# Gate and value bias matmuls of the BitLinear FFN: their order in the accumulation, their row groups, the bias row layout and the planner's bias dependencies

A Trainium2 kernel in raw Bass, reviewed for correctness before it was run.

## The reference

~~~python
import numpy as np
import jax
import jax.numpy as jnp
def _softmax(x, axis=-1):
    return jax.nn.softmax(x, axis=axis)
def _gelu(x):
    return jax.nn.gelu(x, approximate=True)
def _silu(x):
    return jax.nn.silu(x)
def _sigmoid(x):
    return jax.nn.sigmoid(x)
def _layernorm(x, axis=-1, eps=1e-05):
    m = jnp.mean(x, axis=axis, keepdims=True)
    v = jnp.var(x, axis=axis, keepdims=True)
    return (x - m) / jnp.sqrt(v + eps)
def _scatter_add(tgt, idx, src, axis=0):
    return tgt.at[idx].add(src)
def _segment_sum(src, seg, n):
    return jax.ops.segment_sum(src, seg, n)
kernel_name = 'mk_flamingo_gated_d2_seqx_r4_3c956f'
def setup_inputs(seed: int=0):
    np.random.seed(seed)
    _w = jnp.asarray
    def _rec_inputs():
        import jax
        import jax.numpy as jnp
        _rk = jax.random.key(seed)
        x = 4.136e-05 + 0.9999 * jax.random.normal(jax.random.fold_in(_rk, 1), (4, 512, 512), jnp.float32)
        _lenS = 512 - jax.random.randint(jax.random.fold_in(_rk, 7), (4,), 0, max(1, 512 // 4) + 1, jnp.int32)
        _lenS2 = 512 - jax.random.randint(jax.random.fold_in(_rk, 8), (4,), 0, max(1, 512 // 4) + 1, jnp.int32)
        _ctx_1024P = jax.random.normal(jax.random.fold_in(_rk, 11), (4, 16, 256), jnp.float32)
        _ctx_1024c = jax.random.dirichlet(jax.random.fold_in(_rk, 511), 0.3 * jnp.ones((16,), jnp.float32), (4, 512))
        _ctx_1024t = jnp.einsum('bsk,bkd->bsd', _ctx_1024c, _ctx_1024P)
        _ctx_1024t = _ctx_1024t * jax.lax.rsqrt(jnp.mean(jnp.square(_ctx_1024t)) + 1e-12) * 0.953939
        ctx_1024 = -0.000292821 + 1.00034 * (_ctx_1024t + 0.3 * jax.random.normal(jax.random.fold_in(_rk, 611), (4, 512, 256), jnp.float32))
        _g = jax.random.normal(jax.random.fold_in(_rk, 9001), (2, 2), jnp.float32)
        _g = jnp.sign(_g) * jnp.maximum(jnp.abs(_g), 1.0) + (_g == 0) * 1.0
        g_xattn = _g[0]
        g_ffn = _g[1]
        return (x, ctx_1024, g_xattn, g_ffn)
    x, ctx_1024, g_xattn, g_ffn = _rec_inputs()
    def _L0_xattn_setup():
        import jax, jax.numpy as jnp
        import numpy as np
        import math
        B, L, DM = (2, 512, 256)
        DS, DC, EXP = (16, 4, 2)
        DI = EXP * DM
        DR = math.ceil(DM / 16)
        DT_MIN, DT_MAX, DT_FLOOR = (0.001, 0.1, 0.0001)
        def _ssm_forward(hidden_states, z, in_proj_w, conv_w, conv_b, x_proj_w, dt_proj_w, dt_proj_b, A_log, D):
            b = hidden_states.shape[0]
            x = jnp.einsum('ed,bld->bel', in_proj_w, hidden_states)
            xp = jnp.pad(x, ((0, 0), (0, 0), (DC - 1, 0)))
            xc = jax.lax.conv_general_dilated(xp, conv_w[:, None, :], window_strides=(1,), padding='VALID', dimension_numbers=('NCH', 'OIH', 'NCH'), feature_group_count=DI)
            u = jax.nn.silu(xc + conv_b[None, :, None])
            x_dbl = jnp.einsum('ke,bel->bkl', x_proj_w, u)
            dt_lo = x_dbl[:, :DR]
            Bm = x_dbl[:, DR:DR + DS]
            Cm = x_dbl[:, DR + DS:]
            delta = jax.nn.softplus(jnp.einsum('er,brl->bel', dt_proj_w, dt_lo) + dt_proj_b[None, :, None])
            A = -jnp.exp(A_log)
            def step(state, xs):
                d_t, B_t, C_t, u_t = xs
                dA = jnp.exp(d_t[..., None] * A)
                state = state * dA + (d_t * u_t)[..., None] * B_t[:, None, :]
                y_t = jnp.einsum('ben,bn->be', state, C_t)
                return (state, y_t)
            xs = (jnp.moveaxis(delta, -1, 0), jnp.moveaxis(Bm, -1, 0), jnp.moveaxis(Cm, -1, 0), jnp.moveaxis(u, -1, 0))
            state0 = jnp.zeros((b, DI, DS), delta.dtype)
            _, ys = jax.lax.scan(step, state0, xs)
            y = jnp.moveaxis(ys, 0, -1)
            y = y + D[None, :, None] * u
            y = y * jax.nn.silu(z)
            return jnp.swapaxes(y, 1, 2)
        key = jax.random.key(seed)
        ks = jax.random.split(key, 8)
        hidden_states = jax.random.normal(ks[0], (B, L, DM), jnp.float32)
        z = jax.random.normal(ks[1], (B, DI, L), jnp.float32)
        in_proj_w = jax.random.normal(ks[2], (DI, DM), jnp.float32) * DM ** (-0.5)
        conv_w = jax.random.normal(ks[3], (DI, DC), jnp.float32) * DC ** (-0.5)
        conv_b = jnp.zeros((DI,), jnp.float32)
        x_proj_w = jax.random.normal(ks[4], (DR + 2 * DS, DI), jnp.float32) * DI ** (-0.5)
        dt_std = DR ** (-0.5)
        dt_proj_w = jax.random.uniform(ks[5], (DI, DR), jnp.float32, -dt_std, dt_std)
        dt = jnp.exp(jax.random.uniform(ks[6], (DI,), jnp.float32) * (math.log(DT_MAX) - math.log(DT_MIN)) + math.log(DT_MIN))
        dt = jnp.clip(dt, DT_FLOOR)
        dt_proj_b = dt + jnp.log(-jnp.expm1(-dt))
        A_log = jnp.log(jnp.broadcast_to(jnp.arange(1, DS + 1, dtype=jnp.float32), (DI, DS)))
        D = jnp.ones((DI,), jnp.float32)
        return dict(hidden_states=hidden_states, z=z, in_proj_w=in_proj_w, conv_w=conv_w, conv_b=conv_b, x_proj_w=x_proj_w, dt_proj_w=dt_proj_w, dt_proj_b=dt_proj_b, A_log=A_log, D=D)
    _L0_xattn_all = _L0_xattn_setup()
    _L0_xattn_in = {k: v for k, v in _L0_xattn_all.items() if k in ('in_proj_w', 'conv_w', 'conv_b', 'x_proj_w', 'dt_proj_w', 'dt_proj_b', 'A_log', 'D')}
    del _L0_xattn_all
    def _L0_ffn_setup():
        import jax, jax.numpy as jnp
        import numpy as np
        D_MODEL = 512
        HIDDEN = 4 * D_MODEL
        B, S = (2, 1024)
        def bit_linear(x, w, b):
            gamma_x = jnp.clip(jnp.max(jnp.abs(x), axis=-1, keepdims=True), 1e-05, None)
            scale_x = 127.0 / gamma_x
            x_dq = jnp.clip(jnp.round(x * scale_x), -128.0, 127.0) / scale_x
            x_ste = x + jax.lax.stop_gradient(x_dq - x)
            gamma_w = jnp.clip(jnp.mean(jnp.abs(w)), 1e-05, None)
            w_dq = jnp.clip(jnp.round(w / gamma_w), -1.0, 1.0) * gamma_w
            w_ste = w + jax.lax.stop_gradient(w_dq - w)
            return jnp.einsum('bsd,hd->bsh', x_ste, w_ste) + b
        key = jax.random.key(seed)
        ks = jax.random.split(key, 7)
        std = 0.02
        return {'x': jax.random.normal(ks[0], (B, S, D_MODEL), dtype=jnp.float32), 'gate_w': jax.random.normal(ks[1], (HIDDEN, D_MODEL), dtype=jnp.float32) * std, 'gate_b': jnp.zeros((HIDDEN,), dtype=jnp.float32), 'val_w': jax.random.normal(ks[2], (HIDDEN, D_MODEL), dtype=jnp.float32) * std, 'val_b': jnp.zeros((HIDDEN,), dtype=jnp.float32), 'out_w': jax.random.normal(ks[3], (D_MODEL, HIDDEN), dtype=jnp.float32) * std, 'out_b': jnp.zeros((D_MODEL,), dtype=jnp.float32)}
    _L0_ffn_all = _L0_ffn_setup()
    _L0_ffn_in = {k: v for k, v in _L0_ffn_all.items() if k in ('gate_w', 'gate_b', 'val_w', 'val_b', 'out_w', 'out_b')}
    del _L0_ffn_all
    def _L1_xattn_setup():
        import jax, jax.numpy as jnp
        import numpy as np
        EPS = 1e-05
        def rmsnorm(x, g, eps=EPS):
            var = jnp.mean(jnp.square(x), axis=-1, keepdims=True)
            return x * jax.lax.rsqrt(var + eps) * g
        key = jax.random.key(seed)
        ks = jax.random.split(key, 8)
        B, Sq, Skv = (2, 1024, 128)
        dim, cdim, H, D = (512, 256, 16, 128)
        inner = H * D
        s = lambda f: 1.0 / np.sqrt(f)
        return {'hidden_states': jax.random.normal(ks[0], (B, Sq, dim), jnp.float32), 'encoder_hidden_states': jax.random.normal(ks[1], (B, Skv, cdim), jnp.float32), 'Wq': jax.random.normal(ks[2], (dim, inner), jnp.float32) * s(dim), 'Wk': jax.random.normal(ks[3], (cdim, inner), jnp.float32) * s(cdim), 'Wv': jax.random.normal(ks[4], (cdim, inner), jnp.float32) * s(cdim), 'Wo': jax.random.normal(ks[5], (inner, dim), jnp.float32) * s(inner), 'gq': jnp.ones((D,), jnp.float32), 'gk': jnp.ones((D,), jnp.float32)}
    _L1_xattn_all = _L1_xattn_setup()
    _L1_xattn_in = {k: v for k, v in _L1_xattn_all.items() if k in ('Wq', 'Wk', 'Wv', 'Wo', 'gq', 'gk')}
    del _L1_xattn_all
    def _L1_ffn_setup():
        import jax, jax.numpy as jnp
        import numpy as np
        NUM_EXPERTS = 4
        key = jax.random.key(seed)
        k1, k2, k3 = jax.random.split(key, 3)
        B, N, H = (8, 512, 512)
        E = NUM_EXPERTS
        I = H * 4 // E
        x = jax.random.normal(k1, (B, N, H), dtype=jnp.float32)
        gate_up_proj = jax.random.normal(k2, (E, H, 2 * I), dtype=jnp.float32) * 0.02
        down_proj = jax.random.normal(k3, (E, I, H), dtype=jnp.float32) * 0.02
        return {'x': x, 'gate_up_proj': gate_up_proj, 'down_proj': down_proj}
    _L1_ffn_all = _L1_ffn_setup()
    _L1_ffn_in = {k: v for k, v in _L1_ffn_all.items() if k in ('gate_up_proj', 'down_proj')}
    del _L1_ffn_all
    return {'x': x, 'ctx_1024': ctx_1024, 'g_xattn': g_xattn, 'g_ffn': g_ffn, 'L0_xattn_in_proj_w': _L0_xattn_in['in_proj_w'], 'L0_xattn_conv_w': _L0_xattn_in['conv_w'], 'L0_xattn_conv_b': _L0_xattn_in['conv_b'], 'L0_xattn_x_proj_w': _L0_xattn_in['x_proj_w'], 'L0_xattn_dt_proj_w': _L0_xattn_in['dt_proj_w'], 'L0_xattn_dt_proj_b': _L0_xattn_in['dt_proj_b'], 'L0_xattn_A_log': _L0_xattn_in['A_log'], 'L0_xattn_D': _L0_xattn_in['D'], 'L0_ffn_gate_w': _L0_ffn_in['gate_w'], 'L0_ffn_gate_b': _L0_ffn_in['gate_b'], 'L0_ffn_val_w': _L0_ffn_in['val_w'], 'L0_ffn_val_b': _L0_ffn_in['val_b'], 'L0_ffn_out_w': _L0_ffn_in['out_w'], 'L0_ffn_out_b': _L0_ffn_in['out_b'], 'L1_xattn_Wq': _L1_xattn_in['Wq'], 'L1_xattn_Wk': _L1_xattn_in['Wk'], 'L1_xattn_Wv': _L1_xattn_in['Wv'], 'L1_xattn_Wo': _L1_xattn_in['Wo'], 'L1_xattn_gq': _L1_xattn_in['gq'], 'L1_xattn_gk': _L1_xattn_in['gk'], 'L1_ffn_gate_up_proj': _L1_ffn_in['gate_up_proj'], 'L1_ffn_down_proj': _L1_ffn_in['down_proj']}
def reference(x, ctx_1024, g_xattn, g_ffn, L0_xattn_in_proj_w, L0_xattn_conv_w, L0_xattn_conv_b, L0_xattn_x_proj_w, L0_xattn_dt_proj_w, L0_xattn_dt_proj_b, L0_xattn_A_log, L0_xattn_D, L0_ffn_gate_w, L0_ffn_gate_b, L0_ffn_val_w, L0_ffn_val_b, L0_ffn_out_w, L0_ffn_out_b, L1_xattn_Wq, L1_xattn_Wk, L1_xattn_Wv, L1_xattn_Wo, L1_xattn_gq, L1_xattn_gk, L1_ffn_gate_up_proj, L1_ffn_down_proj):
    import jax
    import jax.numpy as jnp
    def _L0_xattn_ref(hidden_states, z, in_proj_w, conv_w, conv_b, x_proj_w, dt_proj_w, dt_proj_b, A_log, D):
        import jax, jax.numpy as jnp
        import numpy as np
        import math
        B, L, DM = (2, 512, 256)
        DS, DC, EXP = (16, 4, 2)
        DI = EXP * DM
        DR = math.ceil(DM / 16)
        DT_MIN, DT_MAX, DT_FLOOR = (0.001, 0.1, 0.0001)
        def _ssm_forward(hidden_states, z, in_proj_w, conv_w, conv_b, x_proj_w, dt_proj_w, dt_proj_b, A_log, D):
            b = hidden_states.shape[0]
            x = jnp.einsum('ed,bld->bel', in_proj_w, hidden_states)
            xp = jnp.pad(x, ((0, 0), (0, 0), (DC - 1, 0)))
            xc = jax.lax.conv_general_dilated(xp, conv_w[:, None, :], window_strides=(1,), padding='VALID', dimension_numbers=('NCH', 'OIH', 'NCH'), feature_group_count=DI)
            u = jax.nn.silu(xc + conv_b[None, :, None])
            x_dbl = jnp.einsum('ke,bel->bkl', x_proj_w, u)
            dt_lo = x_dbl[:, :DR]
            Bm = x_dbl[:, DR:DR + DS]
            Cm = x_dbl[:, DR + DS:]
            delta = jax.nn.softplus(jnp.einsum('er,brl->bel', dt_proj_w, dt_lo) + dt_proj_b[None, :, None])
            A = -jnp.exp(A_log)
            def step(state, xs):
                d_t, B_t, C_t, u_t = xs
                dA = jnp.exp(d_t[..., None] * A)
                state = state * dA + (d_t * u_t)[..., None] * B_t[:, None, :]
                y_t = jnp.einsum('ben,bn->be', state, C_t)
                return (state, y_t)
            xs = (jnp.moveaxis(delta, -1, 0), jnp.moveaxis(Bm, -1, 0), jnp.moveaxis(Cm, -1, 0), jnp.moveaxis(u, -1, 0))
            state0 = jnp.zeros((b, DI, DS), delta.dtype)
            _, ys = jax.lax.scan(step, state0, xs)
            y = jnp.moveaxis(ys, 0, -1)
            y = y + D[None, :, None] * u
            y = y * jax.nn.silu(z)
            return jnp.swapaxes(y, 1, 2)
        return _ssm_forward(hidden_states, z, in_proj_w, conv_w, conv_b, x_proj_w, dt_proj_w, dt_proj_b, A_log, D)
    def _L0_ffn_ref(x, gate_w, gate_b, val_w, val_b, out_w, out_b):
        import jax, jax.numpy as jnp
        import numpy as np
        D_MODEL = 512
        HIDDEN = 4 * D_MODEL
        B, S = (2, 1024)
        def bit_linear(x, w, b):
            gamma_x = jnp.clip(jnp.max(jnp.abs(x), axis=-1, keepdims=True), 1e-05, None)
            scale_x = 127.0 / gamma_x
            x_dq = jnp.clip(jnp.round(x * scale_x), -128.0, 127.0) / scale_x
            x_ste = x + jax.lax.stop_gradient(x_dq - x)
            gamma_w = jnp.clip(jnp.mean(jnp.abs(w)), 1e-05, None)
            w_dq = jnp.clip(jnp.round(w / gamma_w), -1.0, 1.0) * gamma_w
            w_ste = w + jax.lax.stop_gradient(w_dq - w)
            return jnp.einsum('bsd,hd->bsh', x_ste, w_ste) + b
        gate = jax.nn.silu(bit_linear(x, gate_w, gate_b))
        val = bit_linear(x, val_w, val_b)
        return bit_linear(gate * val, out_w, out_b)
    def _L1_xattn_ref(hidden_states, encoder_hidden_states, Wq, Wk, Wv, Wo, gq, gk):
        import jax, jax.numpy as jnp
        import numpy as np
        EPS = 1e-05
        def rmsnorm(x, g, eps=EPS):
            var = jnp.mean(jnp.square(x), axis=-1, keepdims=True)
            return x * jax.lax.rsqrt(var + eps) * g
        B, Sq, _ = hidden_states.shape
        Skv = encoder_hidden_states.shape[1]
        D = gq.shape[0]
        H = Wq.shape[1] // D
        scale = 1.0 / np.sqrt(D)
        q = (hidden_states @ Wq).reshape(B, Sq, H, D)
        k = (encoder_hidden_states @ Wk).reshape(B, Skv, H, D)
        v = (encoder_hidden_states @ Wv).reshape(B, Skv, H, D)
        q = rmsnorm(q, gq)
        k = rmsnorm(k, gk)
        scores = jnp.einsum('bqhd,bkhd->bhqk', q, k) * scale
        attn = jax.nn.softmax(scores, axis=-1)
        out = jnp.einsum('bhqk,bkhd->bqhd', attn, v)
        out = out.reshape(B, Sq, H * D)
        return out @ Wo
    def _L1_ffn_ref(x, gate_up_proj, down_proj):
        import jax, jax.numpy as jnp
        import numpy as np
        NUM_EXPERTS = 4
        B, N, H = x.shape
        E, _, two_I = gate_up_proj.shape
        I = two_I // 2
        G = N // E
        x4 = x.reshape(B, G, E, H)
        gu = jnp.einsum('bgeh,ehd->bged', x4, gate_up_proj)
        gate, up = (gu[..., :I], gu[..., I:])
        inter = jax.nn.silu(gate) * up
        out = jnp.einsum('bgei,eih->bgeh', inter, down_proj)
        return out.reshape(B, N, H)
    x = x + jnp.tanh(g_xattn[0]) * _L0_xattn_ref(ctx_1024, _layernorm(x, axis=-1), L0_xattn_in_proj_w, L0_xattn_conv_w, L0_xattn_conv_b, L0_xattn_x_proj_w, L0_xattn_dt_proj_w, L0_xattn_dt_proj_b, L0_xattn_A_log, L0_xattn_D)
    x = x + jnp.tanh(g_ffn[0]) * _L0_ffn_ref(_layernorm(x, axis=-1), L0_ffn_gate_w, L0_ffn_gate_b, L0_ffn_val_w, L0_ffn_val_b, L0_ffn_out_w, L0_ffn_out_b)
    x = x + jnp.tanh(g_xattn[1]) * _L1_xattn_ref(_layernorm(x, axis=-1), ctx_1024, L1_xattn_Wq, L1_xattn_Wk, L1_xattn_Wv, L1_xattn_Wo, L1_xattn_gq, L1_xattn_gk)
    x = x + jnp.tanh(g_ffn[1]) * _L1_ffn_ref(_layernorm(x, axis=-1), L1_ffn_gate_up_proj, L1_ffn_down_proj)
    return x
_drawn_inputs = setup_inputs
def setup_inputs(seed=0):
    import zlib
    import numpy as np
    out = dict(_drawn_inputs(seed))
    spreads = {'g_ffn': (-1.0, 0.6),
     'L0_xattn_conv_b': (0.0, 0.307),
     'L0_xattn_D': (1.0, 0.2),
     'L0_ffn_gate_b': (0.0, 0.8),
     'L0_ffn_val_b': (0.0, 0.8),
     'L0_ffn_out_b': (0.0, 0.1),
     'L1_xattn_gq': (1.0, 0.2),
     'L1_xattn_gk': (1.0, 0.2)}
    factors = {'L0_xattn_dt_proj_w': 7.329, 'L0_xattn_dt_proj_b': 3.221}
    for name, (base, spread) in spreads.items():
        noise = np.random.default_rng([zlib.crc32(name.encode()), seed]).standard_normal(out[name].shape)
        drawn = base * np.exp(spread * noise) if base else spread * noise
        out[name] = jnp.asarray(drawn.astype(out[name].dtype))
    for name, factor in factors.items():
        out[name] = (out[name] * factor).astype(out[name].dtype)
    return out
~~~

## The kernel before

This version passed the check below.

Parts that the change does not touch are left out, as marked.

~~~python
import concourse.bass as bass
from concourse import mybir
from contextlib import ExitStack
F32 = mybir.dt.float32
BF16 = mybir.dt.bfloat16
FP8 = mybir.dt.float8e4
ALU = mybir.AluOpType
ACT = mybir.ActivationFunctionType
AXX = mybir.AxisListType.X
NB, L, DX, DC = 4, 512, 512, 256
NS = 16
HID = 2048
NH, HD = 16, 128
GH = 4
NJ = NB * NH
NE, IE = 4, 512
MAGIC = 12582912.0
EPS = 1e-5
NST = 3
NKS = 3
NWO = 4
UW = 27744
SEMS = """
# ... lines 24 to 44 left out
QUANT = []
# ... lines 46 to 49 left out
MAMBA = [("conv", t) for t in range(4)] + [("silu", 0), ("xp", 0), ("dt", 0), ("exp", 0), ("one", 0)]
# ... lines 51 to 66 left out
FFN = ffn_order()
XT = [("st", t) for t in range(4)] + [("hn", t) for t in range(4)] + [("xt", t) for t in range(4)]
LBANK = {}
# ... lines 70 to 86 left out
KV = [(b, q, k, i) for b in range(NB) for q in range(4) for k, i in
      [("k", 0), ("k", 1), ("k", 2), ("k", 3), ("v", 0), ("v", 1), ("n", 0), ("v", 2), ("nv", 0), ("v", 3)] + ([("r", 0)] if q == 3 else [])]
ATTN = [x for j in range(2) for x in [("q", j, k) for k in range(4)] + [("nq", j, 0)][:1 - j]]
# ... lines 90 to 104 left out
ABANK = {}
# ... lines 106 to 113 left out
EXP = [("ln", 0, 0)] + [("turn", 0, b) for b in range(3)]
for ex in range(NE):
    EXP += [("gu", ex, i) for i in range(len(expert_cols(ex)))] + [("next", ex, 0)] + [("dn", ex, b) for b in range(NB)]
ENGINES = ("PE", "DVE", "ACT", "POOL", "SP", "DMA")
def mamba(b):
# ... lines 119 to 122 left out
    for kind, i in MAMBA:
        if kind == "conv":
            part((kind, i), [("PE", 1.75), ("ACT", 0.6), ("DVE", 2.9)], *([(b - 1, "yt", 3)] if b else []))
        elif kind in ("silu", "xp", "dt", "exp", "one"):
            does, last = {"silu": ([("ACT", 3.6)], ("conv", 3)), "xp": ([("PE", 3.4), ("ACT", 0.6)], ("silu", 0)), "dt": ([("PE", 3.4), ("ACT", 2.5)], ("xp", 0)),
                          "exp": ([("ACT", 3.2)], ("dt", 0)), "one": ([("DVE", 1.2), ("ACT", 3.2)], ("exp", 0))}[kind]
            part((kind, i), does, last)
        elif kind == "soft":
            part((kind, i), [("DVE", 1.3)], ("one", 0), *([(0, "put", 2, 3)] if b == 1 else []))
        elif kind == "init":
            part((kind, i), [("DVE", 1.8 if b else 0.3), ("ACT", 1.4)], ("soft", 7))
        elif kind == "mul":
            part((kind, i), [("DVE", 1.35)], *([(0, "out", i - 3)] if not b and i > 2 else []))
        elif kind == "scan":
            part((kind, i), [("DVE", 2.45), ("ACT", 1.4)], ("scan", i - 1) if i else ("init", 0))
        elif kind == "out":
            part((kind, i), [("DVE", 2.6)] if b else [("DVE", 1.3), ("PE", 1.75)])
        elif kind == "ln":
            part((kind, i), [("DVE", 1.0), ("POOL", 1.0)], *([(NB, "w", 4 * b - 5, 3)] if b > 1 else []))
        elif kind == "hn":
            part((kind, i), [("DVE", 0.6), ("ACT", 0.6)], ("ln", i), ("out", 31))
        elif kind == "gate":
            part((kind, i), [("DVE", 2.9 if b else 6.0)], ("hn", 3))
        elif kind == "yt":
            part((kind, i), [("PE", 0.5), ("DVE", 0.8)], ("gate", 0))
    return out
def forward(b):
    out = []
    def part(name, does, *needs, take=(), free=()):
        out.append(("F", does, [(b, *n) if isinstance(n[0], str) else n for n in needs], (b, *name), [LBANK[(b, *x)] for x in take], [LBANK[(b, *x)] for x in free]))
    for kind, t, k in FFN:
        name = (kind, t, k)
        if kind == "m":
            pair = [("g", t, k // 2), ("v", t, k // 2)]
            if k % 2:
                part(name, [("DVE", 1.6)], ("m", t, k - 1), free=pair)
            else:
                part(name, [("PE", 2.6), ("ACT", 0.7)], ("e", t, 2), take=pair)
        elif kind == "e":
            if k == 0:
                part(name, [("DVE", 1.0), ("POOL", 1.1)], ("yt", 3), *([] if b else [(0, "put", 2, 3)]))
            elif k == 1:
                part(name, [("DVE", 4.4)], ("e", t, 0))
            else:
                part(name, [("PE", 0.45), ("ACT", 0.7)], ("e", t, 1), take=[("e", t)], free=[("e", t)])
        elif k == 0:
            part(name, [("DVE", 5.4)], ("m", t, 7))
        elif k < 3:
            pair = [("ht", t, 2 * k - 2), ("ht", t, 2 * k - 1)]
            part(name, [("PE", 0.6), ("ACT", 1.2)], ("l", t, 0), take=pair, free=pair)
        elif k == 3:
            part(name, [("PE", 3.5)], ("l", t, 1), ("l", t, 2), take=[("o", t)])
        else:
            part(name, [("DVE", 0.8)], ("l", t, 3), free=[("o", t)])
    for kind, t in XT:
        if kind == "st":
            part(("xst", t), [("DVE", 1.0), ("POOL", 1.0)], ("l", t, 4))
        elif kind == "hn":
            part(("xhn", t), [("DVE", 0.6)], ("xst", t))
        else:
            part(("xxt", t), [("PE", 0.6), ("ACT", 0.7)], ("xhn", t), *([(NB, "q", NH * (b - 1) - 1, 3)] if b > 1 else []), take=[("xt", t)], free=[("xt", t)])
    return out
def weights():
    out = []
    for kind, w, c in QUANT:
        ring = [x for x in QUANT if x[0] != "bias"]
        n = ring.index((kind, w, c)) if kind != "bias" else 0
        needs = [(0, *ring[n - NST])] if n >= NST else []
        if kind == "abs":
            out.append(("Q", [("DMA", 5.0), ("ACT", 2.0)], needs, (0, kind, w, c), [], []))
        elif kind == "put":
            out.append(("Q", [("DMA", 5.0)] + ([] if c else [("DVE", 0.2), ("PE", 0.2)]) + [("DVE", 2.6 if c else 3.3), ("ACT", 2.0)], needs, (0, kind, w, c), [], []))
        else:
            out.append(("Q", [("ACT", 1.1), ("DVE", 2.4)] if c < 2 else [("DVE", 1.2)], [], (0, kind, w, c), [], []))
    return out
def keys():
    out, turn = [], -1
    for n, (b, q, kind, i) in enumerate(KV):
        does = {"k": [("PE", 1.75), ("ACT", 1.2)], "v": [("PE", 1.75), ("ACT", 0.6)], "n": [("PE", 3.7)], "nv": [("ACT", 0.25)] + ([("POOL", 11.4)] if q == 3 else []), "r": [("PE", 0.2), ("ACT", 0.3)]}[kind]
        turn += kind != "nv"
        needs = {"nv": [("K", n - 2)], "n": [("K", n - 3)], "r": [("K", n - 2)]}.get(kind, [])
        out.append(("K", does, needs, ("K", n), [] if kind == "nv" else [4 + turn % 2], [4 + (turn - 1) % 2] if kind == "nv" else [] if kind == "n" else [4 + turn % 2]))
    return out
def context():
    out = []
    for kind, j, k in ATTN:
        does = {"q": [("PE", 0.86)] + ([("ACT", 1.3)] if k == 3 else []), "nq": [("PE", 0.92), ("ACT", 0.3), ("POOL", 1.1)], "s": [("PE", 0.86), ("DVE", 0.9)], "ex": [("ACT", 0.95)],
                "rc": [("POOL", 5.4)], "t": [("PE", 0.56), ("ACT", 0.6)], "mix": [("PE", 3.45), ("ACT", 0.6)], "w": [("PE", 3.45), ("DVE", 0.8)]}[kind]
        needs = {"q": [(j // NH, "xxt", 3)] + ([] if j else [("K", len(KV) - 1)]), "nq": [(NB, "q", j, 3)], "s": [(NB, "nq", j, 0)] + ([(NB, "t", j - 2, 3)] if j > 1 else []), "ex": [(NB, "s", j, 3)], "rc": [(NB, "ex", j, 3)],
                 "t": [(NB, "rc", j, 0)] + ([(NB, "mix", j - 1, 0)] if j else []), "mix": [(NB, "t", j, 3)], "w": [(NB, "mix", GH * j + GH - 1, 0)]}[kind]
        bank = [ABANK[x] for x in [(kind, j, k)] if x in ABANK]
        out.append(("A", does, needs, (NB, kind, j, k), bank if kind != "q" or k == 0 else [], bank if kind != "q" or k == 3 else []))
    return out
def experts():
    out = []
    for kind, ex, p in EXP:
        does = {"ln": [("DVE", 3.0), ("POOL", 2.0), ("DVE", 1.8)], "turn": [("PE", 0.5), ("ACT", 0.6)], "gu": [("PE", 6.9), ("ACT", 0.6), ("DVE", 0.7)], "next": [("PE", 1.8), ("ACT", 2.4)], "dn": [("PE", 3.45), ("DVE", 0.8)]}[kind]
        if kind == "gu" and ex == 0:
            does = [("PE", 5.2 if p < 4 else 1.8), ("ACT", 0.5), ("DVE", 0.6)]
        needs = [(NB - 1, "xxt", 3), (NB, "w", 11, 3)] if kind == "ln" else [("E", 0)] if kind == "turn" else [("E", 3)] if kind == "gu" else [("E", len(out) - 1)]
        if (ex, p) != (0, 0) and kind != "turn" and not (ex == 0 and kind == "gu" and p < 4):
            needs.append((NB, "w", NJ // GH - 1, 3))
        out.append(("E", does, needs, ("E", len(out)), [], []))
    return out
FIRST = {"PE": "MFAQKE", "DVE": "AFMQKE", "ACT": "AFMQKE", "POOL": "AFMQKE", "DMA": "QMAFKE"}
def plan():
    streams = {"F": [x for b in range(NB) for x in forward(b)], "M": [x for b in range(NB) for x in mamba(b)],
               "Q": weights(), "K": keys(), "A": context(), "E": experts()}
    steps = {(s, e): [(i, k) for i, x in enumerate(parts) for k, (on, _) in enumerate(x[1]) if on == e] for s, parts in streams.items() for e in ENGINES}
    at = dict.fromkeys(steps, 0)
# ... lines 233 to 236 left out
    def tell(s, e, i):
        order[e] += [s] * (i + 1 - told[s, e])
        told[s, e] = max(told[s, e], i + 1)
    while True:
        best = None
        for (s, e), l in steps.items():
# ... lines 243 to 282 left out
def flamingo(nc, A, out):
    ctx = ExitStack()
    with ctx:
        def sb(name, shape, dt=F32):
            return ctx.enter_context(nc.sbuf_tensor("s_" + name, shape, dt))
        S = {n: ctx.enter_context(nc.semaphore(n)) for n in SEMS}
        bcd = nc.dram_tensor("bc_scratch", [NB, 2 * NS, L], F32, kind="Internal").ap()
        x3d = nc.dram_tensor("x3_scratch", [NB * L, DX], F32, kind="Internal").ap()
        brd = nc.dram_tensor("bias_scratch", [128, 1024], BF16, kind="Internal").ap()
        kTd = nc.dram_tensor("k_scratch", [NJ, 128, L], F32, kind="Internal").ap()
        Vd = nc.dram_tensor("v_scratch", [NJ, 128, L], F32, kind="Internal").ap()
        rkd = nc.dram_tensor("rk_scratch", [NJ, L], F32, kind="Internal").ap()
# ... lines 295 to 319 left out
        M = sb("M", [128, 5120])
# ... lines 321 to 324 left out
        U = sb("U", [128, UW])
        banks = [ctx.enter_context(nc.psum_tensor(f"p_{i}", [128, 512], F32)) for i in range(8)]
# ... lines 327 to 363 left out
        PT = U[:, 13312:15360].rearrange("p (t n) -> p t n", t=4)
        OT = [U[:, 15360 + 512 * i:15872 + 512 * i] for i in range(NWO)]
        wo = [U[:, 17408 + 512 * i:17920 + 512 * i] for i in range(NWO)]
        kT = [U[:, 19456 + 512 * i:19968 + 512 * i] for i in range(2)]
        V = [U[:, 20480 + 512 * i:20992 + 512 * i].rearrange("p (t n) -> p t n", t=4) for i in range(2)]
# ... lines 369 to 385 left out
        def ebank(i):
            return 6 + i % 2 if i < 12 else i % 8
        def tensor(e):
            freed = {}
            def pe_quant():
                for kind, w, c in QUANT:
                    if kind == "put" and c == 0:
                        e.wait_ge(S["p_set"], 8)
                        e.wait_ge(S["q_sum"], w + 1)
                        if 6 in freed:
                            e.wait_ge(*freed[6])
                        e.matmul(banks[6][:, 0:1], onesf, wab[:, 12 + w:13 + w], start=True, stop=True).then_inc(S["q_mm"], 1)
                        freed[6] = (S["q_thr"], w + 1)
                    yield
            def pe_mamba(b):
                c = bcs[0] if b else cT[0]
                for kind, i in MAMBA:
                    if kind == "conv":
                        if i == 0:
# ... lines 405 to 409 left out
                            e.wait_ge(S["d_ipw"], 16 * (b + 1))
                        bk = LBANK[b, "conv", i]
                        if bk in freed:
                            e.wait_ge(*freed[bk])
                        e.matmul(banks[bk][:], ipw[:, 0, i * 128:(i + 1) * 128], c[:, 0, :], start=True, stop=False)
                        e.matmul(banks[bk][:], ipw[:, 1, i * 128:(i + 1) * 128], c[:, 1, :], start=False, stop=True).then_inc(S["m_ip"], 1)
                        freed[bk] = (S["m_xs"], 4 * b + i + 1)
                    elif kind == "xp":
                        if b == 0:
                            e.wait_ge(S["d_const"], 80)
                        bk = LBANK[b, "xp", 0]
                        e.wait_ge(*freed[bk])
                        for k in range(4):
                            e.wait_ge(S["m_u"], 4 * b + k + 1)
                            ins = e.matmul(banks[bk][0:48, :], xpw[:, k, :], u[:, k, :], start=(k == 0), stop=(k == 3))
                        ins.then_inc(S["m_xp"], 1)
                        freed[bk] = (S["m_xd"], b + 1)
                    elif kind == "dt":
                        e.wait_ge(S["m_xd"], b + 1)
                        for t in range(4):
                            bk = LBANK[b, "dt", t]
                            e.wait_ge(*freed[bk])
                            e.matmul(banks[bk][:], dtw[:, t * 128:(t + 1) * 128], xd[0:16, :], start=True, stop=True).then_inc(S["m_dt"], 1)
                            freed[bk] = (S["m_re"], 4 * b + t + 1)
                    elif kind == "out" and b == 0:
                        n, g = divmod(i, 2)
                        w = two(slots(0)[1][i % 3])
                        e.wait_ge(S["m_c"], i + 1)
                        for t in range(2):
                            ins = e.matmul(banks[2 * g + t][:], identf[:], w[:, t, :], start=(n == 0), stop=(n == NS - 1))
                        ins.then_inc(S["m_y"], 1)
                        for bk in range(4):
                            freed[bk] = (S["m_g"], 4)
                    elif kind == "yt":
                        if i == 0:
                            e.wait_ge(S["m_g"], 4 * b + 4)
                        bk = LBANK[b, "yt", i]
                        e.wait_ge(*freed[bk])
                        for t in range(4):
                            ins = e.transpose(banks[bk][:, t * 128:(t + 1) * 128], M0[:, t, i * 128:(i + 1) * 128], identf[:])
                        ins.then_inc(S["m_yt"], 1)
                        freed[bk] = (S["m_x"], 4 * b + i + 1)
                    yield
            def product(t, bk, ch, wt, o):
                for k in range(4):
                    e.matmul(banks[bk][:], xT[t % 2][:, k, :], wt[:, k, ch * 512:(ch + 1) * 512], start=(k == 0), stop=False)
                r = slice(32 * ch, 32 * ch + 9)
                return e.matmul(banks[bk][:], xT[t % 2][r, 4, :], brow[r, o:o + 512], start=False, stop=True)
            def pe_ffn(b):
                for kind, t, k in FFN:
                    if kind == "e" and k == 2:
                        bk = LBANK[b, "e", t]
                        e.wait_ge(*freed[bk])
                        e.wait_ge(S["f_q"], 4 * b + t + 1)
                        sv = banks[bk][:, 0:320].bitcast(BF16)
                        for i in range(5):
                            ins = e.transpose(sv[:, i * 128:(i + 1) * 128], xb[:, i * 128:(i + 1) * 128], identb[:])
                        ins.then_inc(S["f_t"], 1)
                        freed[bk] = (S["f_x"], 4 * b + t + 1)
                    elif kind == "m" and k % 2 == 0:
                        ch, i = k // 2, 16 * b + 4 * t + k // 2
                        if k == 0:
                            e.wait_ge(S["f_x"], 4 * b + t + 1)
                            if t == 0 and b == 0:
                                e.wait_ge(S["d_brow"], 16)
                                e.wait_ge(S["q_put"], 12)
                        bk = LBANK[b, "g", t, ch]
                        e.wait_ge(*freed[bk])
                        product(t, bk, ch, wqg, 0).then_inc(S["f_g"], 1)
                        freed[bk] = (S["f_p"], i + 1)
                        bk = LBANK[b, "v", t, ch]
                        e.wait_ge(*freed[bk])
                        product(t, bk, ch, wqv, 512).then_inc(S["f_v"], 1)
                        freed[bk] = (S["f_h"], i + 1)
                    elif kind == "l" and k in (1, 2):
                        e.wait_ge(S["f_hq"], 4 * b + t + 1)
                        for k4 in (2 * k - 2, 2 * k - 1):
                            bk = LBANK[b, "ht", t, k4]
                            e.wait_ge(*freed[bk])
                            sv = banks[bk][:, 0:256].bitcast(BF16)
                            for i in range(4):
                                ins = e.transpose(sv[:, i * 128:(i + 1) * 128], hq[:, (4 * k4 + i) * 128:(4 * k4 + i + 1) * 128], identb[:])
                            ins.then_inc(S["f_ht"], 1)
                            freed[bk] = (S["f_hc"], 16 * b + 4 * t + k4 + 1)
                    elif kind == "l" and k == 3:
                        e.wait_ge(S["f_hc"], 16 * b + 4 * t + 4)
                        bk = LBANK[b, "o", t]
                        e.wait_ge(*freed[bk])
                        for i in range(16):
                            ins = e.matmul(banks[bk][:], hT[:, i, :], wqo[:, i, :], start=(i == 0), stop=(i == 15))
                        ins.then_inc(S["f_o"], 1)
                        freed[bk] = (S["f_y"], 4 * b + t + 1)
                    yield
            def pe_turn(b):
                for kind, t in XT:
                    if kind == "xt":
                        bk = LBANK[b, "xt", t]
                        e.wait_ge(*freed[bk])
                        e.wait_ge(S["x_hn"], 4 * b + t + 1)
                        for k in range(4):
                            ins = e.transpose(banks[bk][:, k * 128:(k + 1) * 128], ltmp[t][:, k * 128:(k + 1) * 128], identf[:])
                        ins.then_inc(S["x_t"], 1)
                        freed[bk] = (S["x_c"], 4 * b + t + 1)
                    yield
            def pe_keys():
                turn = 0
                for b, q, kind, i in KV:
                    if kind == "nv":
                        yield
                        continue
# ... lines 520 to 540 left out
                    elif kind == "n":
                        e.wait_ge(S["k_sq"], 4 * n + 4)
                        for h in range(4):
                            for t in range(4):
                                ins = e.matmul(banks[bk][:, 4 * h + t:4 * h + t + 1], ksq[h][:, t * 128:(t + 1) * 128], ones[:], start=True, stop=True)
                        ins.then_inc(S["k_n"], 1)
                        freed[bk] = (S["k_nv"], n + 1)
# ... lines 548 to 552 left out
            def pe_attn():
                for kind, j, k in ATTN:
# ... lines 555 to 572 left out
                    elif kind == "s":
                        if k == 0:
                            e.wait_ge(S["a_qc"], j + 1)
                            e.wait_ge(S[f"d_kt{j % 2}"], 16 * (j // 2 + 1))
                        e.matmul(banks[bk][:], qT[j % 3][:, k * 128:(k + 1) * 128], kT[j % 2], start=True, stop=True).then_inc(S["a_s"], 1)
                        freed[bk] = (S["a_mx"], 4 * j + k + 1)
                    elif kind == "t":
# ... lines 580 to 655 left out
        def vector(e):
# ... lines 657 to 670 left out
            def dve_quant():
                for kind, w, c in QUANT:
# ... lines 673 to 691 left out
                    elif kind == "bias":
                        if c < 2:
# ... lines 694 to 696 left out
                            else:
                                e.wait_ge(*v.now())
                                e.scalar_tensor_tensor(rows_, part, pick[:, 1:2], rows_, ALU.mult, ALU.add).then_inc(*v.up())
                            e.tensor_tensor(raw, raw, part, ALU.subtract).then_inc(S["q_raw"], 1)
                        else:
                            e.wait_ge(*v.now())
                            e.wait_ge(S["q_raw"], 4)
                            e.scalar_tensor_tensor(rows_, raw, pick[:, 2:3], rows_, ALU.mult, ALU.add).then_inc(S["q_row"], 1)
                    yield
            def dve_mamba(b):
                x = xr[b % 2]
                sa, sw, R = slots(b)
                for kind, i in MAMBA:
# ... lines 710 to 790 left out
                    elif kind == "yt":
                        e.wait_ge(S["m_yt"], 4 * b + i + 1)
                        e.scalar_tensor_tensor(x[:, i, :], banks[LBANK[b, "yt", i]][:], gts[:, 0:1], x[:, i, :], ALU.mult, ALU.add).then_inc(S["m_x"], 1)
                    yield
            def quant_row(src, amax, dst, sc, mul, last):
# ... lines 796 to 804 left out
            def dve_ffn(b):
                x = xr[b % 2]
                for kind, t, k in FFN:
# ... lines 808 to 812 left out
                    elif kind == "e" and k == 1:
# ... lines 814 to 817 left out
                        e.wait_ge(S["f_hn"], f + 1)
                        e.tensor_reduce(qt[:, 8:9], xn, AXX, ALU.max, apply_absolute_value=True).then_inc(*v.up())
                        e.wait_ge(*v.now())
                        if f:
# ... lines 822 to 839 left out
                    elif kind == "m" and k % 2 == 1:
                        ch, i = k // 2, 4 * f + k // 2
                        ti = tt[i % 2]
                        e.wait_ge(S["f_th"], i + 1)
                        e.scalar_tensor_tensor(ti, ti, 1.0, banks[LBANK[b, "g", t, ch]][:], ALU.add, ALU.mult).then_inc(S["f_p"], 1)
                        e.wait_ge(S["f_p"], i + 1)
                        e.wait_ge(S["f_sc"], f + 1)
                        e.wait_ge(S["f_v"], i + 1)
                        if ch == 0 and f:
                            e.wait_ge(S["f_hq"], f)
                            if t == 0:
                                e.wait_ge(S["x_t"], 4 * b)
                        e.scalar_tensor_tensor(h[:, ch * 512:(ch + 1) * 512], banks[LBANK[b, "v", t, ch]][:], qt[:, 13:14], ti, ALU.mult, ALU.mult).then_inc(S["f_h"], 1)
                    elif kind == "l" and k == 0:
                        e.wait_ge(S["f_h"], 4 * f + 4)
                        e.tensor_reduce(qt[:, 16:17], h, AXX, ALU.max, apply_absolute_value=True).then_inc(*v.up())
                        e.wait_ge(*v.now())
                        if f:
# ... lines 858 to 862 left out
                    elif kind == "l" and k == 4:
                        e.wait_ge(S["f_o"], f + 1)
                        e.wait_ge(S["f_ob"], f + 1)
                        e.wait_ge(*v.now())
                        e.scalar_tensor_tensor(xt, banks[LBANK[b, "o", t]][:], qt[:, 20:21], xt, ALU.mult, ALU.add).then_inc(S["f_y"], 1)
                    yield
            def dve_turn(b):
# ... lines 870 to 954 left out
        def scalar(e):
# ... lines 956 to 960 left out
            def act_quant():
                for kind, w, c in QUANT:
# ... lines 963 to 968 left out
                    elif kind == "put":
                        n, i = 8 * w + 4 + c, 4 * w + c
                        dst = (wqg, wqv)[w][:, c, :] if w < 2 else wqo[:, 4 * c:4 * c + 4, :].rearrange("p t h -> p (t h)")
                        e.wait_ge(S["q_rnd"], i + 1)
                        e.activation(dst, stg[n % NST], ACT.Copy, bias=-MAGIC, saturate=False).then_inc(S["q_put"], 1)
                    elif kind == "bias" and c < 2:
                        e.wait_ge(S["q_raw"], 2 + c)
                        e.copy(part, raw).then_inc(S["q_part"], 1)
                    yield
            def act_mamba(b):
# ... lines 979 to 986 left out
                for kind, i in MAMBA:
                    if kind == "conv":
                        if i == 0 and b:
                            e.wait_ge(S["m_x"], 4 * b)
                        e.wait_ge(S["m_ip"], 4 * b + i + 1)
                        e.copy(xs_[:, i, 3:515], banks[LBANK[b, "conv", i]][:]).then_inc(S["m_xs"], 1)
                    elif kind == "silu":
                        for t in range(4):
                            e.wait_ge(S["m_ac"], 4 * b + t + 1)
                            e.activation(u[:, t, :], ac[:, t, :], ACT.Silu).then_inc(S["m_u"], 1)
                    elif kind == "xp":
                        e.wait_ge(S["m_xp"], b + 1)
                        e.copy(xd, banks[LBANK[b, "xp", 0]][0:48, :]).then_inc(S["m_xd"], 1)
                    elif kind == "dt":
                        for t in range(4):
                            bk = LBANK[b, "dt", t]
                            e.wait_ge(S["m_dt"], 4 * b + t + 1)
                            e.activation(M0[:, t, :], banks[bk][:], ACT.Abs, bias=dtb[:, t:t + 1]).then_inc(*v.up())
                            e.activation(du[:, t, :], banks[bk][:], ACT.Relu, bias=dtb[:, t:t + 1]).then_inc(S["m_re"], 1)
                    elif kind == "exp":
                        e.wait_ge(*v.now())
# ... lines 1008 to 1024 left out
            def act_ffn(b):
                for kind, t, k in FFN:
                    f, qt = 4 * b + t, fq[:, 32 * t:32 * t + 32]
                    if kind == "e" and k == 2:
                        if f >= 2:
                            e.wait_ge(S["f_v"], 4 * (f - 1))
                        e.wait_ge(S["f_t"], f + 1)
                        e.copy(xT[t % 2].rearrange("p k t -> p (k t)"), banks[LBANK[b, "e", t]][:, 0:320].bitcast(BF16)).then_inc(S["f_x"], 1)
                    elif kind == "m" and k % 2 == 0:
                        i = 4 * f + k // 2
                        e.wait_ge(S["f_g"], i + 1)
                        if k == 0:
                            e.wait_ge(S["f_sc"], f + 1)
                        if i >= 2:
                            e.wait_ge(S["f_h"], i - 1)
                        e.activation(tt[i % 2], banks[LBANK[b, "g", t, k // 2]][:], ACT.Tanh, scale=qt[:, 12:13]).then_inc(S["f_th"], 1)
                    elif kind == "l" and k in (1, 2):
                        for k4 in (2 * k - 2, 2 * k - 1):
                            if k4 == 0 and f:
                                e.wait_ge(S["f_o"], f)
                            e.wait_ge(S["f_ht"], 4 * f + k4 + 1)
                            e.copy(hT[:, 4 * k4:4 * k4 + 4, :].rearrange("p k t -> p (k t)"), banks[LBANK[b, "ht", t, k4]][:, 0:256].bitcast(BF16)).then_inc(S["f_hc"], 1)
                    yield
            def act_turn(b):
                for kind, t in XT:
                    if kind == "xt":
                        if t == 0 and b >= 2:
                            e.wait_ge(S["a_q"], NH * (b - 1))
                        e.wait_ge(S["x_t"], 4 * b + t + 1)
                        e.copy(axT[b % 2][:, :, t * 128:(t + 1) * 128], banks[LBANK[b, "xt", t]][:].rearrange("p (k t) -> p k t", k=4)).then_inc(S["x_c"], 1)
                    yield
            def act_keys():
                turn = 0
                for b, q, kind, i in KV:
# ... lines 1059 to 1072 left out
                    elif kind == "nv":
                        bk = 4 + (9 * n + b + 6) % 2
                        e.wait_ge(S["k_n"], n + 1)
                        if q == 0 and b:
                            e.wait_ge(S["k_t"], b)
                        e.activation(krs[:, 16 * q:16 * q + 16], banks[bk][:, 0:16], ACT.Copy, bias=EPS, scale=1.0 / HD).then_inc(S["k_nv"], 1)
                    elif kind == "r":
                        e.wait_ge(S["k_t"], b + 1)
# ... lines 1081 to 1084 left out
            def act_attn():
                for kind, j, k in ATTN:
# ... lines 1087 to 1098 left out
                    elif kind == "nq":
                        e.wait_ge(S["a_nq"], j + 1)
                        if j >= 3:
                            e.wait_ge(S["a_mx"], 4 * (j - 3) + 4)
                        e.activation(rq, banks[ABANK[kind, j, k]][:, 0:4], ACT.Copy, bias=EPS, scale=1.0 / HD).then_inc(S["a_nqv"], 1)
                    elif kind == "ex":
                        if k == 0:
                            e.wait_ge(S["a_m"], j + 1)
                            if j >= 3:
                                e.wait_ge(S["a_rc"], j - 2)
                        e.activation(Pm[j % 2][:, k, :], Pm[j % 2][:, k, :], ACT.Exp, bias=nm[:, k:k + 1], scale=1.0, accum_out=sm[:, k:k + 1]).then_inc(S["a_e"], 1)
                    elif kind == "t":
                        e.wait_ge(S["a_pt"], 4 * j + k + 1)
# ... lines 1112 to 1156 left out
        def gpsimd(e):
            def setup():
# ... lines 1159 to 1167 left out
                e.tensor_copy(identb[:], identf[:]).then_inc(S["p_set"], 1)
                e.memset(raw, 0.0).then_inc(S["p_set"], 1)
            def power(ap, wait, done):
                e.wait_ge(*wait)
# ... lines 1172 to 1239 left out
        def sync(e):
            def load_x(b):
                e.dma_start(xr[b % 2][:], A["x"][b].rearrange("(t p) d -> p t d", p=128)).then_inc(S[f"d_x{b % 2}"], 16)
            def ctx_view(b):
                return A["ctxT"][b].rearrange("(t p) l -> p t l", p=128)
            def load_ipw():
                e.dma_start(ipw, A["ipwT"].rearrange("(t p) e -> p t e", p=128)).then_inc(S["d_ipw"], 16)
# ... lines 1247 to 1252 left out
                if m >= 0:
                    if m % 8 < 4:
                        e.wait_ge(S["q_abs"], 4 * (m // 8) + m % 8 + 1)
                    else:
                        e.wait_ge(S["q_put"], 4 * (m // 8) + m % 8 - 3)
                if w < 2:
                    e.dma_start(dst, src[:, c, :]).then_inc(S[f"d_st{n % NST}"], 16)
                else:
                    e.dma_start(dst.rearrange("p (t h) -> p t h", t=4), src[:, 4 * c:4 * c + 4, :]).then_inc(S[f"d_st{n % NST}"], 16)
            def load_kw(n):
                if n:
                    e.wait_ge(S["k_k"], 4 * n)
                e.dma_start(wk, wd["Wk"][:, :, n % 4 * 512:n % 4 * 512 + 512]).then_inc(S["d_kw"], 16)
            def load_vw(n):
                if n:
                    e.wait_ge(S["k_v"], 4 * n)
                e.dma_start(wv, wd["Wv"][:, :, n % 4 * 512:n % 4 * 512 + 512]).then_inc(S["d_vw"], 16)
            def setup():
                e.dma_start(small[:], A["small"]).then_inc(S["d_small"], 16)
                load_ipw()
                e.dma_start(cT[0], ctx_view(0)).then_inc(S["d_c0"], 16)
                load_kw(0)
                load_vw(0)
                e.dma_start(xpw[:], A["xpwT"].rearrange("(t p) k -> p t k", p=128)).then_inc(S["d_const"], 16)
                e.dma_start(dtw[:], A["dtwT"]).then_inc(S["d_const"], 16)
                e.dma_start(gts[:, 0:2], A["g_xattn"].partition_broadcast(128)).then_inc(S["d_const"], 16)
                e.dma_start(gts[:, 2:4], A["g_ffn"].partition_broadcast(128)).then_inc(S["d_const"], 16)
                e.dma_start(obt[:], A["out_b"].partition_broadcast(128)).then_inc(S["d_const"], 16)
                load_stage(0)
                load_stage(1)
                for b in range(1, NB):
                    e.dma_start(cT[b], ctx_view(b)).then_inc(S["d_cr"], 16)
                load_x(0)
                e.wait_ge(S["p_set"], 8)
                for ch in range(4):
                    for i, name in enumerate(("gate_b", "val_b")):
                        e.dma_start(raw[32 * ch:32 * ch + 9, 512 * i:512 * i + 512],
                                    A[name][512 * ch:512 * ch + 512].partition_broadcast(9)).then_inc(S["d_raw"], 16)
            def sp_quant():
                n = 0
                for kind, w, c in QUANT:
                    if kind in ("abs", "put"):
                        if n >= 2:
                            load_stage(n)
                        n += 1
                    if (kind, w, c) == QUANT[-1]:
                        e.wait_ge(S["q_row"], 1)
                        e.dma_start(brd, rows_).then_inc(S["d_rows"], 16)
                    yield
            def sp_mamba(b):
                def spread(n):
                    kk = NS * b + n
                    if kk >= 2:
                        e.wait_ge(S["m_c"], 2 * kk - 2)
                    if n == 0 and b:
                        e.wait_ge(S["m_ip"], 4 * b + 4)
                    for i in range(2):
                        e.dma_start(bcs[n % 2][:, i, :], bcd[b, i * NS + n].partition_broadcast(128)).then_inc(S[f"d_bc{n % 2}"], 16)
                for kind, i in MAMBA:
                    if kind == "soft" and i == 0 and b == 1:
                        e.wait_ge(S["q_put"], 12)
                        load_x(1)
                    elif kind == "dt":
                        e.wait_ge(S["m_xd"], b + 1)
                        e.dma_start(bcd[b], xd[16:48, :]).then_inc(S["d_bcw"], 16)
                    elif kind == "exp":
                        e.wait_ge(S["d_bcw"], 16 * (b + 1))
                        spread(0)
                    elif kind == "mul" and i % 2 == 0 and i < 2 * NS - 2:
                        spread(i // 2 + 1)
                    elif kind == "ln" and i == 0 and b + 1 < NB:
                        e.wait_ge(S["m_c"], 32 * (b + 1))
                        e.dma_start(bcs[0][:], ctx_view(b + 1)).then_inc(S["d_cb"], 16)
                        load_ipw()
                    yield
            def sp_ffn(b):
                for kind, t, k in FFN:
                    if kind == "e" and t == 0 and k == 0 and b == 0:
                        e.wait_ge(S["q_put"], 12)
                        e.wait_ge(S["d_rows"], 16)
                        e.dma_start(brow, brd).then_inc(S["d_brow"], 16)
                    yield
            def sp_turn(b):
# ... lines 1336 to 1369 left out
            def sp_attn():
                for kind, j, k in ATTN:
# ... lines 1372 to 1394 left out
                    elif kind == "w" and k == 3:
# ... lines 1396 to 1398 left out
                        if j % 4 == 3:
# ... lines 1400 to 1406 left out
                            if b == 2:
                                e.wait_ge(S["f_o"], 4 * NB)
                                e.wait_ge(S["f_v"], 16 * NB)
                                fetch_w(0)
                    yield
# ... lines 1412 to 1457 left out
def kernel(**inputs):
# ... lines 1459 to 1481 left out
    for name, a in host.items():
        a = np.ascontiguousarray(a)
        arrays[f"in_{name}"] = a
        aps[name] = nc.dram_tensor(f"in_{name}", a.shape, mybir.dt.from_np(a.dtype), kind="ExternalInput").ap()
    o = nc.dram_tensor("out_x", (NB, L, DX), F32, kind="ExternalOutput").ap()
# ... lines 1487 to 1490 left out
~~~

## The change

The bias matmuls for gate and value contract over only nine rows, so each occupies one 32-row group of the PE array. The change issues the two back to back at the head of their accumulation groups, in different row groups and different banks, so that they can overlap in the array. The value bias rows move one row group along when `raw` is loaded, to match. The planner is also told that the three bias-splitting steps follow one another and come after the second weight's first quantised chunk.

~~~diff
--- before.py
+++ after.py
@@ -192,9 +192,9 @@
             out.append(("Q", [("DMA", 5.0), ("ACT", 2.0)], needs, (0, kind, w, c), [], []))
         elif kind == "put":
             out.append(("Q", [("DMA", 5.0)] + ([] if c else [("DVE", 0.2), ("PE", 0.2)]) + [("DVE", 2.6 if c else 3.3), ("ACT", 2.0)], needs, (0, kind, w, c), [], []))
         else:
-            out.append(("Q", [("ACT", 1.1), ("DVE", 2.4)] if c < 2 else [("DVE", 1.2)], [], (0, kind, w, c), [], []))
+            out.append(("Q", [("ACT", 1.1), ("DVE", 2.4)] if c < 2 else [("DVE", 1.2)], [(0, "bias", 0, c - 1) if c else (0, "put", 1, 0)], (0, kind, w, c), [], []))
     return out
 def keys():
     out, turn = [], -1
     for n, (b, q, kind, i) in enumerate(KV):
@@ -449,13 +449,15 @@
                             ins = e.transpose(banks[bk][:, t * 128:(t + 1) * 128], M0[:, t, i * 128:(i + 1) * 128], identf[:])
                         ins.then_inc(S["m_yt"], 1)
                         freed[bk] = (S["m_x"], 4 * b + i + 1)
                     yield
-            def product(t, bk, ch, wt, o):
+            def bias(t, bk, group, o):
+                r = slice(32 * group, 32 * group + 9)
+                e.matmul(banks[bk][:], xT[t % 2][r, 4, :], brow[r, o:o + 512], start=True, stop=False)
+            def product(t, bk, ch, wt):
                 for k in range(4):
-                    e.matmul(banks[bk][:], xT[t % 2][:, k, :], wt[:, k, ch * 512:(ch + 1) * 512], start=(k == 0), stop=False)
-                r = slice(32 * ch, 32 * ch + 9)
-                return e.matmul(banks[bk][:], xT[t % 2][r, 4, :], brow[r, o:o + 512], start=False, stop=True)
+                    ins = e.matmul(banks[bk][:], xT[t % 2][:, k, :], wt[:, k, ch * 512:(ch + 1) * 512], start=False, stop=(k == 3))
+                return ins
             def pe_ffn(b):
                 for kind, t, k in FFN:
                     if kind == "e" and k == 2:
                         bk = LBANK[b, "e", t]
@@ -472,16 +474,17 @@
                             e.wait_ge(S["f_x"], 4 * b + t + 1)
                             if t == 0 and b == 0:
                                 e.wait_ge(S["d_brow"], 16)
                                 e.wait_ge(S["q_put"], 12)
-                        bk = LBANK[b, "g", t, ch]
-                        e.wait_ge(*freed[bk])
-                        product(t, bk, ch, wqg, 0).then_inc(S["f_g"], 1)
-                        freed[bk] = (S["f_p"], i + 1)
-                        bk = LBANK[b, "v", t, ch]
-                        e.wait_ge(*freed[bk])
-                        product(t, bk, ch, wqv, 512).then_inc(S["f_v"], 1)
-                        freed[bk] = (S["f_h"], i + 1)
+                        g, v = LBANK[b, "g", t, ch], LBANK[b, "v", t, ch]
+                        e.wait_ge(*freed[g])
+                        e.wait_ge(*freed[v])
+                        bias(t, g, ch, 0)
+                        bias(t, v, (ch + 1) % 4, 512)
+                        product(t, g, ch, wqg).then_inc(S["f_g"], 1)
+                        freed[g] = (S["f_p"], i + 1)
+                        product(t, v, ch, wqv).then_inc(S["f_v"], 1)
+                        freed[v] = (S["f_h"], i + 1)
                     elif kind == "l" and k in (1, 2):
                         e.wait_ge(S["f_hq"], 4 * b + t + 1)
                         for k4 in (2 * k - 2, 2 * k - 1):
                             bk = LBANK[b, "ht", t, k4]
@@ -1285,9 +1288,10 @@
                 load_x(0)
                 e.wait_ge(S["p_set"], 8)
                 for ch in range(4):
                     for i, name in enumerate(("gate_b", "val_b")):
-                        e.dma_start(raw[32 * ch:32 * ch + 9, 512 * i:512 * i + 512],
+                        r = (ch + i) % 4
+                        e.dma_start(raw[32 * r:32 * r + 9, 512 * i:512 * i + 512],
                                     A[name][512 * ch:512 * ch + 512].partition_broadcast(9)).then_inc(S["d_raw"], 16)
             def sp_quant():
                 n = 0
                 for kind, w, c in QUANT:
~~~

## The check

The check is the build for the chip, then a run in the instruction-level simulator with its race detector on. The run must end, and the outputs must be finite and agree with the reference within bounds. The ways it can end:

A. it passes
B. a data race: two accesses to the same memory (SBUF, PSUM or DRAM) that nothing orders, a PSUM bank conflict among them
C. a semaphore race: a wait that different increments can meet, or an increment or clear that is not ordered with a wait and can change what the wait sees
D. deadlock or hang: instructions wait on each other for ever, whether the build finds the cycle, the simulator stops, or the run times out
E. NaN or inf turns up in an output or on the way
F. wrong values: finite, but they differ from the reference by more than the check allows
G. a read of memory that was never written or still holds another tile's data, or an access out of bounds
H. the build refuses the kernel: no space, an operand or instruction that the hardware rules do not allow, or a check of the builder such as low-precision accumulation
I. the chip stops the program with an error

## The review, before the run

**PSUM accumulation.** `bias` writes `banks[bk][:]` with `start=True`. Its weights `xT[t % 2][r, 4, :]` have 128 columns and its moving operand has 512, so it covers the whole bank on all four quadrants. By the Trainium skill's page on PSUM, the first matmul clears the written-bits of its bank and quadrants and sets them for what it writes. The four `start=False` products therefore add. No element is accumulated before it is written, and only `k == 3` stops.

**Two open groups.** Gate and value groups are now open together. They sit in different banks; `take=pair` holds both from the even "m" part and `free=pair` releases both at the odd part. The value bias's `start=True` cannot clear the gate's bits. Nothing interleaves, since the generator yields only after both products.

**Row groups.** For ch = 0..3 the gate uses groups 0,1,2,3 and the value uses 1,2,3,0. The two always differ and go to different banks. The next write to either bank is a full 128-row matmul, and the next bias matmul into that bank comes only after the wait on its `freed` entry. The old code already placed a nine-row matmul beside full ones in a bank, at every base including 96.

**Bias layout.** The loader uses `r = (ch + i) % 4` with i = 1 for `val_b`, so value chunk ch lands in group (ch+1)%4, columns 512:1024. The reader passes `(ch + 1) % 4, 512`. Gate has i = 0 and group ch. For ch = 3 the value rows are 0..8 on both sides. The eight DMA targets stay disjoint, `d_raw` still receives eight increments of 16, and `p_set` still orders them after the memset. The visible splitting arithmetic acts on whole `part`, `raw` and `rows_` tiles with per-partition `pick` columns. Each group already had to serve both halves, so moving a chunk to another group should not change its treatment.

**Activation side.** `xT[..., 4, :]` holds the split token scale in each group. The old code used each group for both gate and value, so the scale rows carry nothing specific to either.

**Waits before the bias.** At k = 0, `f_x` precedes the bias, and the first trip also waits for `d_brow` and `q_put`. Both `freed[g]` and `freed[v]` now precede any write. `freed[v]` cannot depend on this chunk's gate product: the planner takes both banks before the PE step. Setting `freed[g]` never changes `freed[v]`, so the key exists as before.

**Counts and reuse.** `f_g` and `f_v` still rise once per chunk, four per tile. ACT rewrites `xT` after `f_v >= 4*(f-1)`, which covers tile f-2. The bias reads precede that last value product in PE order. `f_p` and `f_h` still release the banks.

**Names.** `product` has lost its offset and its two visible callers are updated. Local `g` and `v` are not otherwise used in `pe_ffn`.

**Numerics.** Integer products now accumulate onto a fractional bias instead of receiving it last. With LN amax about 3.5, mean |w| about 0.016 and bias 0.8, the bias is about 1800. An fp32 ulp there is about 1.2e-4, so a few extra roundings are about 1e-7 relative. An occasional flip at the hidden requantisation is possible, as it was before.

**Least trusted place: the planner.** The new needs alter the order on every engine. ACT's `q_raw` waits of 2 and 3 already demand this chain: the bias follows a second increment before it, and split 1 follows split 0. The edges make the plan nearer to the real waits. They require `QUANT` to name its entries `("bias", 0, c)`, which is not shown; a different middle index would stall the plan. A late bias could also trap DVE behind FFN work while PE waits for `d_brow`. The old version had the same in-order Q constraint, which makes that unlikely.

A 82%, B 3%, C 1%, D 7%, E 0.5%, F 3.5%, G 1%, H 1.5%, I 0.5%

Forecast: A

## The result

The version passed the check. It also gave the right result on a Trainium2 chip.

## Which parts matter

Each of these was run through the same check:

- the change without its part at lines 1289 to 1289 (from `e.dma_start(raw[32 * ch:32 * ch + 9, 512 * i:512 * i + 512],`) of the kernel before: gave wrong values ("output 0 (4, 512, 512): relative error 2.228e-01 (under 2e-2 is asked for); farthest at (3, 366, 485): -1.7159700393676758 for -2.8657066822052")

## Why

The riskiest place is the pairing of the loader with the reader. The loader sets `r = (ch + i) % 4` and writes `raw[32 * r:32 * r + 9, 512 * i:512 * i + 512]`. Gate has i = 0, so gate chunk ch stays in group ch. Value has i = 1, so value chunks 0, 1, 2, 3 go to groups 1, 2, 3, 0. The reader calls `bias(t, g, ch, 0)` and `bias(t, v, (ch + 1) % 4, 512)`, which names the same groups and the same column halves.

One run decides this place. With the loader's part left out, value chunk ch stays in group ch while the reader still looks in `(ch + 1) % 4`. Value chunk 0 then receives the bias of chunk 1, and chunk 3 receives that of chunk 0. Every value is finite and initialised, so nothing but the comparison objects: "relative error 2.228e-01 (under 2e-2 is asked for)".

The rotation also needs the steps between `raw` and `brow` to treat all four groups alike. The visible steps act on whole tiles, as in `e.tensor_tensor(raw, raw, part, ALU.subtract)`, with a per-partition factor from `pick`. The eight loads still cover the same eight disjoint blocks, and each still adds 16 to `d_raw`. The lines that build `pick`, and some of the lines that work on `raw`, are left out; the pass shows that they allow the rotation.

The second place is the accumulation. `bias` opens the group with `start=True`, and all four products carry `start=False`. The Trainium skill's page "PSUM — Partial Sum Buffer" says that an opening matmul clears the written-bits of the bank over the quadrants it writes, and that later ones add where a bit is set. The bias output is `banks[bk][:]`, 128 partitions by 512 columns, so it sets the bits for the whole bank. Had the old `start=(k == 0)` stayed on the first product, that product would have overwritten the bias. This slip was not run.

The third place is that two groups are now open at once. They use `LBANK[b, "g", t, ch]` and `LBANK[b, "v", t, ch]`, and the planner takes both before the PE work (`take=pair`) and frees them only at the odd step (`free=pair`). The banks differ, so the value's opening matmul cannot clear the gate's bits. The row groups differ for every ch as well. Equal row groups would not change the sums on this reading; they would only take away the overlap that the rotation is for.

The fourth place is the waits. `e.wait_ge(*freed[g])` and `e.wait_ge(*freed[v])` now both stand before the first write. Each bank's release was recorded by its previous user, and the value bank's release does not depend on the current chunk's gate product. `f_g` and `f_v` still rise once per chunk. ACT rewrites an `xT` slot only after `f_v` reaches `4 * (f - 1)`, the count at the end of tile f-2, and the bias reads precede that last value product on PE.

The planner's new chain between the three bias steps agrees with waits that already exist. ACT waits for `q_raw` at `2 + c`, each of the two splits adds one to `q_raw`, and the third step waits for 4. So the order 0, 1, 2 was already forced. The new edge from the second weight's first chunk to step 0 fits ACT's wait for 2, but the lines that make those two earlier increments are left out.

The evidence does not settle whether the planner's edges were needed, since no run left them out. It does not show how the planner would treat a name that does not exist, and it gives no time, so the overlap itself is unproved.

## On a chip

A simulator pass leaves open whether two nine-row matmuls in different row groups, which may overlap in the array, write cleanly; the PSUM page warns that different row tiles must not write one bank and quadrant at the same time. Here they write different banks, and the run on a Trainium2 chip gave the right result. That rests on the code, the skill page and the stated chip result.

## The review in hindsight

The forecast was right. The deciding step was working the group arithmetic on both sides: the loader's `r = (ch + i) % 4` against the reader's `(ch + 1) % 4, 512`, including the wrap at ch = 3. The run without the loader's part shows that this pairing does carry the result.

The step on the written-bits was needed too, though no run left it to fail. It checked that the bias output covers the whole bank before treating the `start=False` products as additions.

The place named as least trusted was the planner. There the review rested partly on an assumption about `QUANT` names, and said so; the pass shows that the plan could be built. The remark that "The old version had the same in-order Q constraint" has support in the visible lines: each engine's generator walks `QUANT` in order, and the `q_raw` counts tie the ACT and DVE steps together. How the planner interleaves the streams is in lines left out. The loader and reader pairing is the part of the change whose loss is shown to break the result, but its indices could be checked from the printed lines, so it was sound to trust the planner less.

## What to carry to other kernels

When a layout is rotated or permuted, write out the writer's index and the reader's index for every chunk, the wrap included; a mismatch can read valid data of the wrong chunk, as here, and then it shows in the comparison with a reference. When a small matmul is moved to the head of an accumulation group, check that it covers every element that the later ones add to, and that it alone carries the start flag. When two groups are opened together, check that they lie in different PSUM banks or quadrants; when their matmuls use different row groups and may overlap in the array, check that they write different banks.
